# Reordering the attention-to-shared-expert tail across the tensor, scalar and vector queues, with a new order of the shared up-projections over PSUM banks

A Trainium2 kernel in raw Bass, reviewed for correctness before it was run.

## The reference

~~~python
import numpy as np
import jax
import jax.numpy as jnp
def _softmax(x, axis=-1):
    return jax.nn.softmax(x, axis=axis)
def _gelu(x):
    return jax.nn.gelu(x, approximate=True)
def _silu(x):
    return jax.nn.silu(x)
def _sigmoid(x):
    return jax.nn.sigmoid(x)
def _layernorm(x, axis=-1, eps=1e-05):
    m = jnp.mean(x, axis=axis, keepdims=True)
    v = jnp.var(x, axis=axis, keepdims=True)
    return (x - m) / jnp.sqrt(v + eps)
def _scatter_add(tgt, idx, src, axis=0):
    return tgt.at[idx].add(src)
def _segment_sum(src, seg, n):
    return jax.ops.segment_sum(src, seg, n)
kernel_name = 'mk_pixart_resid_d1_seqx_r8_116e7c'
def setup_inputs(seed: int=0):
    np.random.seed(seed)
    _w = jnp.asarray
    def _rec_inputs():
        import jax
        import jax.numpy as jnp
        _rk = jax.random.key(seed)
        x = -0.0002928 + 1 * jax.random.normal(jax.random.fold_in(_rk, 1), (8, 128, 256), jnp.float32)
        _lenS = 128 - jax.random.randint(jax.random.fold_in(_rk, 7), (8,), 0, max(1, 128 // 4) + 1, jnp.int32)
        _lenS2 = 128 - jax.random.randint(jax.random.fold_in(_rk, 8), (8,), 0, max(1, 128 // 4) + 1, jnp.int32)
        _ctx_2048P = jax.random.normal(jax.random.fold_in(_rk, 11), (8, 16, 256), jnp.float32)
        _ctx_2048c = jax.random.dirichlet(jax.random.fold_in(_rk, 511), 0.3 * jnp.ones((16,), jnp.float32), (8, 128))
        _ctx_2048t = jnp.einsum('bsk,bkd->bsd', _ctx_2048c, _ctx_2048P)
        _ctx_2048t = _ctx_2048t * jax.lax.rsqrt(jnp.mean(jnp.square(_ctx_2048t)) + 1e-12) * 0.953939
        ctx_2048 = -1.39393e-06 + 0.999914 * (_ctx_2048t + 0.3 * jax.random.normal(jax.random.fold_in(_rk, 611), (8, 128, 256), jnp.float32))
        itok_B_779_1933 = jax.random.randint(jax.random.fold_in(_rk, 12), (8,), 779, 1934, jnp.int32)
        return (x, ctx_2048, itok_B_779_1933)
    x, ctx_2048, itok_B_779_1933 = _rec_inputs()
    def _L0_xcond_setup():
        import jax, jax.numpy as jnp
        import numpy as np
        NUM_HEADS = 8
        HEAD_DIM = 64
        AVG_K_LENGTH = 20
        SCALE = 1.0 / (HEAD_DIM ** 0.5 * float(np.log(AVG_K_LENGTH)))
        key = jax.random.key(seed)
        k1, k2, k3, k4 = jax.random.split(key, 4)
        B, HD, LQ, LK = (4, NUM_HEADS * HEAD_DIM, 256, 256)
        q = jax.random.normal(k1, (B, HD, LQ), dtype=jnp.float32)
        k = jax.random.normal(k2, (B, HD, LK), dtype=jnp.float32)
        v = jax.random.normal(k3, (B, HD, LK), dtype=jnp.float32)
        k_length = jax.random.randint(k4, (B,), 64, LK + 1, dtype=jnp.int32)
        return {'q': q, 'k': k, 'v': v, 'k_length': k_length}
    _L0_xcond_all = _L0_xcond_setup()
    _L0_xcond_in = {k: v for k, v in _L0_xcond_all.items() if k in ()}
    del _L0_xcond_all
    def _L0_ffn_setup():
        import jax, jax.numpy as jnp
        import numpy as np
        B, S, D = (4, 256, 256)
        E = 8
        H = 352
        CAP_F = 1.0
        def _moe(x, Wg, W1, W3, W2, sw1, sw3, sw2):
            b, sl, d = x.shape
            T = b * sl
            C = int(CAP_F * T / E)
            xt = x.reshape(T, d)
            probs = jax.nn.softmax(xt @ Wg, axis=-1)
            eidx = jnp.argmax(probs, axis=-1)
            gate = jnp.take_along_axis(probs, eidx[:, None], 1)[:, 0]
            oh = jax.nn.one_hot(eidx, E, dtype=jnp.int32)
            pos = (jnp.cumsum(oh, axis=0) * oh).sum(-1) - 1
            keep = pos < C
            flat = jnp.where(keep, eidx * C + pos, E * C)
            xd = jnp.zeros((E * C, d), x.dtype).at[flat].set(xt, mode='drop')
            xd = xd.reshape(E, C, d)
            h = jax.nn.silu(jnp.einsum('ecd,edh->ech', xd, W1)) * jnp.einsum('ecd,edh->ech', xd, W3)
            oe = jnp.einsum('ech,ehd->ecd', h, W2).reshape(E * C, d)
            out = jnp.take(oe, jnp.minimum(flat, E * C - 1), axis=0)
            out = out * (gate * keep.astype(x.dtype))[:, None]
            shared = jax.nn.silu(xt @ sw1) * (xt @ sw3) @ sw2
            return (out + shared).reshape(b, sl, d)
        key = jax.random.key(seed)
        ks = jax.random.split(key, 8)
        s = lambda fan: 1.0 / np.sqrt(fan)
        return {'x': jax.random.normal(ks[0], (B, S, D), jnp.float32), 'Wg': jax.random.normal(ks[1], (D, E), jnp.float32) * s(D), 'W1': jax.random.normal(ks[2], (E, D, H), jnp.float32) * s(D), 'W3': jax.random.normal(ks[3], (E, D, H), jnp.float32) * s(D), 'W2': jax.random.normal(ks[4], (E, H, D), jnp.float32) * s(H), 'sw1': jax.random.normal(ks[5], (D, H), jnp.float32) * s(D), 'sw3': jax.random.normal(ks[6], (D, H), jnp.float32) * s(D), 'sw2': jax.random.normal(ks[7], (H, D), jnp.float32) * s(H)}
    _L0_ffn_all = _L0_ffn_setup()
    _L0_ffn_in = {k: v for k, v in _L0_ffn_all.items() if k in ('Wg', 'W1', 'W3', 'W2', 'sw1', 'sw3', 'sw2')}
    del _L0_ffn_all
    return {'x': x, 'ctx_2048': ctx_2048, 'itok_B_779_1933': itok_B_779_1933, 'L0_ffn_Wg': _L0_ffn_in['Wg'], 'L0_ffn_W1': _L0_ffn_in['W1'], 'L0_ffn_W3': _L0_ffn_in['W3'], 'L0_ffn_W2': _L0_ffn_in['W2'], 'L0_ffn_sw1': _L0_ffn_in['sw1'], 'L0_ffn_sw3': _L0_ffn_in['sw3'], 'L0_ffn_sw2': _L0_ffn_in['sw2']}
def reference(x, ctx_2048, itok_B_779_1933, L0_ffn_Wg, L0_ffn_W1, L0_ffn_W3, L0_ffn_W2, L0_ffn_sw1, L0_ffn_sw3, L0_ffn_sw2):
    import jax
    import jax.numpy as jnp
    def _L0_xcond_ref(q, k, v, k_length):
        import jax, jax.numpy as jnp
        import numpy as np
        NUM_HEADS = 8
        HEAD_DIM = 64
        AVG_K_LENGTH = 20
        SCALE = 1.0 / (HEAD_DIM ** 0.5 * float(np.log(AVG_K_LENGTH)))
        b, hd, lq = q.shape
        lk = k.shape[-1]
        d = hd // NUM_HEADS
        qh = q.reshape(b, NUM_HEADS, d, lq)
        kh = k.reshape(b, NUM_HEADS, d, lk)
        vh = v.reshape(b, NUM_HEADS, d, lk)
        s = SCALE * jnp.log(k_length.astype(jnp.float32))[:, None, None, None]
        attn = jnp.einsum('bhdq,bhdk->bhqk', qh, kh)
        attn = jax.nn.softmax(s * attn, axis=-1)
        out = jnp.einsum('bhqk,bhdk->bhdq', attn, vh)
        return out.reshape(b, hd, lq)
    def _L0_ffn_ref(x, Wg, W1, W3, W2, sw1, sw3, sw2):
        import jax, jax.numpy as jnp
        import numpy as np
        B, S, D = (4, 256, 256)
        E = 8
        H = 352
        CAP_F = 1.0
        def _moe(x, Wg, W1, W3, W2, sw1, sw3, sw2):
            b, sl, d = x.shape
            T = b * sl
            C = int(CAP_F * T / E)
            xt = x.reshape(T, d)
            probs = jax.nn.softmax(xt @ Wg, axis=-1)
            eidx = jnp.argmax(probs, axis=-1)
            gate = jnp.take_along_axis(probs, eidx[:, None], 1)[:, 0]
            oh = jax.nn.one_hot(eidx, E, dtype=jnp.int32)
            pos = (jnp.cumsum(oh, axis=0) * oh).sum(-1) - 1
            keep = pos < C
            flat = jnp.where(keep, eidx * C + pos, E * C)
            xd = jnp.zeros((E * C, d), x.dtype).at[flat].set(xt, mode='drop')
            xd = xd.reshape(E, C, d)
            h = jax.nn.silu(jnp.einsum('ecd,edh->ech', xd, W1)) * jnp.einsum('ecd,edh->ech', xd, W3)
            oe = jnp.einsum('ech,ehd->ecd', h, W2).reshape(E * C, d)
            out = jnp.take(oe, jnp.minimum(flat, E * C - 1), axis=0)
            out = out * (gate * keep.astype(x.dtype))[:, None]
            shared = jax.nn.silu(xt @ sw1) * (xt @ sw3) @ sw2
            return (out + shared).reshape(b, sl, d)
        return _moe(x, Wg, W1, W3, W2, sw1, sw3, sw2)
    x = x + _L0_xcond_ref(_layernorm(x, axis=-1), ctx_2048, ctx_2048, itok_B_779_1933)
    x = x + _L0_ffn_ref(_layernorm(x, axis=-1), L0_ffn_Wg, L0_ffn_W1, L0_ffn_W3, L0_ffn_W2, L0_ffn_sw1, L0_ffn_sw3, L0_ffn_sw2)
    return x
_drawn_inputs = setup_inputs
def setup_inputs(seed=0):
    import zlib
    import numpy as np
    out = dict(_drawn_inputs(seed))
    spreads = {}
    factors = {}
    for name, (base, spread) in spreads.items():
        noise = np.random.default_rng([zlib.crc32(name.encode()), seed]).standard_normal(out[name].shape)
        drawn = base * np.exp(spread * noise) if base else spread * noise
        out[name] = jnp.asarray(drawn.astype(out[name].dtype))
    for name, factor in factors.items():
        out[name] = (out[name] * factor).astype(out[name].dtype)
    return out
~~~

## The kernel before

This version passed the check below.

Parts that the change does not touch are left out, as marked.

~~~python
from contextlib import ExitStack
import concourse.bass as bass
import numpy as np
from concourse import mybir
F32 = mybir.dt.float32
F32R = mybir.dt.float32r
BF16 = mybir.dt.bfloat16
I32 = mybir.dt.int32
U32 = mybir.dt.uint32
ALU = mybir.AluOpType
ACT = mybir.ActivationFunctionType
AX_X = mybir.AxisListType.X
P = 128
B, D = 8, 256
H, HD = 8, 16
NH = B * H
NG = NH // 4
E, C, F = 8, 128, 352
DC = D // P
FC = 3
FL = F - 2 * P
SCALE = 1.0 / (64 ** 0.5 * float(np.log(20)))
EPS = 1e-5
HEADS = (0, 2, 5, 7, 1, 3, 4, 6)
ROWS = 32
NS = 3
NPT = 3
LAG = 7
TURNS = NH // 2
FIRST = 12
UNREAD_FIRST = 13
UNREAD = {0: 2, 2: 2, 4: 4, 6: 3, 7: 2, 8: 2, 9: 2}
CHUNKS = ((0, 1), (1, 2), (2, 4), (4, 6), (6, B))
EAGER = 2
LATE = {2: 3, 3: 7, 4: 14}
IDENT, TRI, ECOL, NUMBER = 0, P, 2 * P, 2 * P + B * E
OWN, SHIFT = NUMBER + B, NUMBER + B + 2
CONST_COLS = SHIFT + 2
WG = E
S1, S3, S2 = 0, DC * (F + WG), DC * (F + WG) + DC * F
SCOLS = S2 + FC * D
W1, W3, W2 = 0, DC * F, 2 * DC * F
WCOLS = W2 + FC * D
UP_HALVES = ((W1, W3), (W3, W2))
UP_PIECES = [(n * F, (n + 1) * F) for n in range(2 * DC)]
EXPERT_SPLIT = TURNS
NW = 5
DW = D + 2
NO_TOKEN = 4 * B * P
LOADS = ((0, 1), (1, 2), (2, 4), (4, E))
END = TURNS + LAG
def turns(offset, *last):
    return [4 * b + offset for b in range(B - len(last))] + [END + n for n in last]
WEIGH = [(2 * m + LAG + 3, 2 * m + LAG + 4) for m in range(NG - 1)] + [(END, END)]
OUT_COPY, OUT_TURN, OUT_SCALE = turns(LAG + 6, 1), turns(LAG + 7, 4), turns(LAG + 7, 5)
OUT_BACK, OUT_ADD = turns(LAG + 8, 6), turns(LAG + 8, 7)
SHIFTED = 5
def tokens_at(shifted, offset, last):
    return shifted + [4 * b + offset for b in range(SHIFTED, B - 1)] + [END + last]
STATS = tokens_at([4 * b + LAG + 9 for b in range(SHIFTED)], LAG + 8, 7)
TRSTD = tokens_at([4 * b + LAG + 10 for b in range(SHIFTED)], LAG + 9, 8)
TNORM = tokens_at([4 * b + LAG + 11 for b in range(SHIFTED)], LAG + 9, 9)
TTURN = [4 * b + LAG + 14 for b in range(SHIFTED - 1)] + [TURNS + 4, END + 1, END + 2]
THI, TLOW = TTURN, TTURN
STEADY = TURNS + 1
FOURS = 2 * (STEADY - LAG)
FOURS_BANKS = ((0, 1, 2, 4), (5, 3, 0, 1), (2, 4, 5, 3))
def shifted_bank(n):
    return NS + n % NS if n < FOURS else FOURS_BANKS[(n - FOURS) // 4][(n - FOURS) % 4]
def banks_last_head(n):
    return next((k for k in range(n - 1, -1, -1) if shifted_bank(k) == shifted_bank(n)), None)
SHARED_SPLIT = 14
SHARED_PIECES = [(n * SCOLS // 6, (n + 1) * SCOLS // 6) for n in range(6)]
VALUES = [2 * n for n in range(B // 2)]
MROW = [4 * b + 4 for b in range(B)]
X_USERS = sorted((t, kind, b) for kind, of in (("maxima", MROW), ("output", OUT_TURN), ("back", OUT_BACK),
                                               ("tokens", TTURN)) for b, t in enumerate(of))
ROUTE = ("lmax", "ldif", "cand", "first", "oh", "rec", "lsum", "ltwo", "gate", "cum", "pos", "past", "slot",
         "idx")
ROUTED = ((0, 4), (4, B))
HALF = B // 2
UPS = ((0, 2), (0, 0), (1, 2), (0, 1), (1, 0), (1, 1))
UP_BANK = (0, 1, 0, 2, 1, 2)
ROWS_OF = (P, P, FL)
def routed(part, step):
    return part * len(ROUTE) + ROUTE.index(step) + 1
def constants():
    c = np.zeros((P, CONST_COLS), np.float32)
    r = np.arange(P)
    c[r, IDENT + r] = 1.0
    c[:, TRI:TRI + P] = r[:, None] <= r[None, :]
    c[:, ECOL:NUMBER] = np.tile(E - np.arange(E), B)[None, :]
    c[:, NUMBER:OWN] = P * np.arange(B)[None, :] + r[:, None]
    for half in range(2):
        c[:, OWN + half] = r // HD % 2 == half
        c[:, SHIFT + half] = r % ROWS == HD * (1 - half)
    return c
def block_kernel(nc, x, ctx_in, lens, wg, w1, w3, w2, sw1, sw3, sw2, consts, out):
    with ExitStack() as es:
        def sb(name, shape, dt):
            return es.enter_context(nc.sbuf_tensor(name, shape, dt))
        def sem(name):
            return es.enter_context(nc.semaphore(name))
        xd_dram = nc.dram_tensor("expert_rows", [E * C, DW], F32, kind="Internal").ap()
        out_rows = out.rearrange("b p d -> (b p) d")
        cst = sb("cst", [P, CONST_COLS], F32)
        trib = sb("trib", [P, P], BF16)
        onesb = sb("onesb", [P, P], BF16)
        xs = sb("xs", [P, B, D], F32)
        rk = sb("rk", [P, B, DW], F32)
        st = sb("st", [P, B, 6], F32)
        mv = sb("mv", [P, B, 2], F32)
        lnv = sb("lnv", [P, B], F32)
        rstd = sb("rstd", [P, B], F32)
        rs = sb("rs", [P, B, 2], F32)
        mrs = sb("mrs", [P, B, 2], F32)
        leni = sb("leni", [P, B], I32)
        lenf = sb("lenf", [P, B], F32)
        lnlen = sb("lnlen", [P, B], F32)
        lnown = sb("lnown", [P, B, 2], F32)
        epst = sb("epst", [P, 1], F32)
        nm = sb("nm", [P, 2, 2, H], F32)
        mrow = sb("mrow", [H, 2, D], F32)
        rinv = sb("rinv", [P, 2, 2 * H], F32)
        att = sb("att", [P, 2, 2, P], F32)
        st2 = sb("st2", [P, B, 6], F32)
        mv2 = sb("mv2", [P, B, 2], F32)
        lnv2 = sb("lnv2", [P, B], F32)
        rstd2 = sb("rstd2", [P, B], F32)
        mrs2 = sb("mrs2", [P, B], F32)
# ... lines 131 to 156 left out
        with ExitStack() as attention:
            def attend(name, shape):
                return attention.enter_context(nc.sbuf_tensor(name, shape, F32))
# ... lines 160 to 182 left out
        bank = [es.enter_context(nc.psum_tensor(f"bank{i}", [P, 512], F32)) for i in range(8)]
        O, X = bank[6], bank[7]
# ... lines 185 to 304 left out
        def _(pool):
# ... lines 306 to 335 left out
            queries(1, 1)
            def token_norm(b):
                pool.wait_ge(x_rstd, b + 1)
                nc.gpsimd.tensor_scalar(mrs2[:, b:b + 1], mv2[:, b, 0:1], rstd2[:, b:b + 1], -1.0, ALU.mult,
# ... lines 340 to 361 left out
            for t in range(STEADY):
# ... lines 363 to 370 left out
                if t in TNORM[:B - 2]:
                    token_norm(TNORM.index(t))
                i, rest = divmod(t - SHARED_SPLIT, 3)
                if rest == 0 and 0 <= i < len(SHARED_PIECES):
# ... lines 375 to 377 left out
            for n in range(1, 6):
                split_expert(n)
            token_norm(B - 4)
            split_expert(6)
            split_expert(7)
            token_norm(B - 3)
            for n in range(8, 2 * len(UP_PIECES)):
                split_expert(n)
# ... lines 386 to 415 left out
        def _(dve):
# ... lines 417 to 479 left out
            def token_stats(b):
# ... lines 481 to 483 left out
                nc.vector.bn_aggr(mv2[:, b, :], st2[:, b, :]).then_inc(x_mv, 1)
            def token_norm(b):
                dve.wait_ge(x_rstd, b + 1)
                nc.vector.tensor_scalar(x2[:, b, 0:D], xs[:, b, :], mv2[:, b, 0:1], rstd2[:, b:b + 1],
                                        ALU.subtract, ALU.mult).then_inc(x2_made, 1)
            def low_tokens(b):
                dve.wait_ge(x_hi, b + 1)
                nc.vector.tensor_tensor(xlo[:, b].rearrange("p c t -> p (c t)"), (X if b < B - 1 else last_bank)[:, 0:D],
                                        xhi[:, b].rearrange("p c t -> p (c t)").bitcast(F32),
                                        ALU.subtract).then_inc(x_lo, 1)
            def choose(part):
                a, z = ROUTED[part]
                wide = [P, z - a, E]
# ... lines 497 to 525 left out
            def weigh_tokens(part):
# ... lines 527 to 534 left out
                nc.vector.reciprocal(x2[:, a:z, D + 1:DW], gate[:, a:z].unsqueeze(2)).then_inc(route, 1)
            def shared_hidden(k):
                rows = ROWS_OF[UPS[k][1]]
                dve.wait_ge(silu_done, k + 1)
                nc.vector.tensor_tensor(sig[k % 3][0:rows], u3_bank[UP_BANK[k]][0:rows, :], sig[k % 3][0:rows],
                                        ALU.mult).then_inc(h_made, 1)
            for t in range(STEADY):
# ... lines 542 to 553 left out
                for when, work in ((OUT_SCALE, scale_output), (OUT_ADD, add_attention), (STATS, token_stats),
                                     (TNORM[B - 2:], token_norm), (TLOW[:B - 2], low_tokens)):
                    if t in when:
                        work(when.index(t) + (B - 2 if work is token_norm else 0))
                if t == TURNS:
                    dve.wait_ge(v_turned, B // 2)
                    dve.wait_ge(k_eager, 2 * EAGER)
                    dve.wait_ge(k_made, 2 * (B - EAGER))
                    nc.vector.memset(lgt, 0.0).then_inc(lgt_set, 1)
            def shared_low(k):
                half, f = UPS[k]
                rows = ROWS_OF[f]
                dve.wait_ge(h_hi, k + 1)
                nc.vector.tensor_tensor(hTlo[0:rows, half, f], sig[k % 3][0:rows], hThi[0:rows, half, f].bitcast(F32),
                                        ALU.subtract).then_inc(h_lo, 1)
            def shared_add(b):
                dve.wait_ge(down_done, b + 1)
                nc.vector.tensor_tensor(xs[:, b, :], base_bank[b % len(base_bank)][:, 0:D], xs[:, b, :],
                                        ALU.add).then_inc(shared_added, 1)
            def expert_low(e, k):
                a, z = UP_HALVES[k]
                dve.wait_ge(ew_hi, 2 * (e - 2) + k + 1)
                nc.vector.tensor_tensor(elo[e % 4][:, a:z], wup[e][:, a:z], ehi[e % 4][:, a:z].bitcast(F32),
                                        ALU.subtract).then_inc(ew_lo, 1)
            def rows_low(e):
                dve.wait_ge(xe_hi, e + 1)
                if e >= 2:
                    dve.wait_ge(e_up, e - 1)
                rows_bank = ht_bank[e] if e < 2 else y_bank[e % 2]
                nc.vector.tensor_tensor(rlo[:, e % 2], rows_bank[:, 0:D], rhi[:, e % 2].bitcast(F32),
                                        ALU.subtract).then_inc(xe_lo, 1)
            def expert_hidden(e):
                dve.wait_ge(e_silu, e + 1)
                if e >= 2:
                    dve.wait_ge(eh_turned, e - 1)
                nc.vector.tensor_tensor(he[:, e % 2, 0:F], eu3_bank[e % 2][:, 0:F], sig[e % 2][:, 0:F],
                                        ALU.mult).then_inc(e_h, 1)
            def expert_out(e):
                dve.wait_ge(gathered[e], 16)
                dve.wait_ge(e_down, e + 1)
                nc.vector.scalar_tensor_tensor(res[:, e, :], y_bank[(e + 1) % 2][:, 0:D], xe[:, e, D + 1:DW],
                                               res[:, e, :], ALU.mult, ALU.add).then_inc(e_out, 1)
            low_tokens(3)
            scale_output(5)
            add_attention(5)
            token_stats(5)
            low_tokens(4)
            scale_output(6)
            add_attention(6)
            token_stats(6)
            low_tokens(5)
            token_norm(6)
            scale_output(B - 1)
            low_tokens(B - 2)
            add_attention(B - 1)
            token_stats(B - 1)
            dve.wait_ge(shifted, NH)
            nc.vector.memset(he[:, :, F:], 0.0).then_inc(hpad_set, 1)
            token_norm(B - 1)
            low_tokens(B - 1)
            shared_hidden(0)
            choose(0)
            shared_hidden(1)
            weigh_tokens(0)
            find_rows(0)
            shared_low(0)
            shared_low(1)
            shared_hidden(2)
            choose(1)
            shared_hidden(3)
            weigh_tokens(1)
            find_rows(1)
            shared_low(2)
            shared_low(3)
            shared_hidden(4)
            shared_low(4)
            shared_hidden(5)
            shared_add(0)
            shared_low(5)
            for b in range(1, B - 1):
                shared_add(b)
                if b in (3, 5):
                    expert_low(2, (b - 3) // 2)
            rows_low(0)
            shared_add(B - 1)
            rows_low(1)
            for e in range(E):
                expert_hidden(e)
                if e >= 2:
                    expert_out(e - 2)
                if e + 2 < E:
                    rows_low(e + 2)
                    if e >= 1:
                        expert_low(e + 2, 0)
                        expert_low(e + 2, 1)
            expert_out(E - 2)
            expert_out(E - 1)
        @block.scalar
        def _(act):
            for i in range(EAGER):
                act.dma_start(cs[:, i, :], ctx_in[i]).then_inc(ld_ctx[i], 16)
            nc.scalar.preload_act_table_set("natural_log_exp_and_others")
            act.wait_ge(eps_set, 1)
            def eager_keys(b):
                act.wait_ge(ld_ctx[b], 16)
                act.wait_ge(ld_cst, 16)
                for half in range(2):
                    nc.scalar.activation(kz[:, b, half, :], cs[:, b, :], ACT.Identity,
                                         scale=cst[:, OWN + half:OWN + half + 1],
                                         bias=cst[:, SHIFT + half:SHIFT + half + 1]).then_inc(k_eager, 1)
            def query_rstd(i):
                a, z = CHUNKS[i]
                act.wait_ge(q_mv, z)
                nc.scalar.activation(lnv[:, a:z], mv[:, a:z, 1], ACT.Ln, bias=epst[:, 0:1]).then_inc(q_ln, 1)
                act.wait_ge(q_ln, i + 1)
                nc.scalar.activation(rstd[:, a:z], lnv[:, a:z], ACT.Exp, scale=-0.5).then_inc(q_rstd, 1)
            def values(n):
                act.wait_ge(v_turned, n + 1)
                if n == 0:
                    act.wait_ge(ones_set, 2)
                nc.scalar.copy(vext[:, 2 * n:2 * n + 2, :, :, 0:HD].rearrange("p b c h d -> p (b c) h d"),
                               O[:].rearrange("p (n h d) -> p n h d", n=4, h=H)).then_inc(v_copied, 1)
            act.wait_ge(len_f, 1)
            nc.scalar.activation(lnlen[:], lenf[:], ACT.Ln).then_inc(len_ln, 1)
            def maxima_rows(b):
                act.wait_ge(nm_turned, b + 1)
# ... lines 680 to 682 left out
            def exponentials(n):
# ... lines 684 to 687 left out
                nc.scalar.activation(pt[:, g % NPT, n % 4, :], bank[shifted_bank(n)][:], ACT.Exp).then_inc(exped, 1)
            def copy_output(b):
                act.wait_ge(valued, 2 * b + 2)
                if b >= 2:
# ... lines 692 to 698 left out
            def high_tokens(b):
                act.wait_ge(x_turned, b + 1)
                nc.scalar.copy(xhi[:, b].rearrange("p c t -> p (c t)"),
                               (X if b < B - 1 else last_bank)[:, 0:D]).then_inc(x_hi, 1)
            def half_tanh(part):
                a, z = ROUTED[part]
                act.wait_ge(route, routed(part, "ldif"))
                nc.scalar.activation(ltan[:, a:z, :], ldif[:, a:z, :], ACT.Tanh, scale=0.5).then_inc(route_tanh, 1)
                act.wait_ge(route_tanh, 2 * part + 1)
                nc.scalar.activation(lden[:, a:z, :], ltan[:, a:z, :], ACT.Copy, scale=-1.0, bias=1.0).then_inc(route_tanh, 1)
            def shared_silu(k):
                rows = ROWS_OF[UPS[k][1]]
                act.wait_ge(up_done, k + 1)
                if k >= 3:
                    act.wait_ge(h_lo, k - 2)
                nc.scalar.activation(sig[k % 3][0:rows], u1_bank[UP_BANK[k]][0:rows, :], ACT.Silu).then_inc(silu_done, 1)
            def shared_logits(half):
                act.wait_ge(up_done, UPS.index((half, 2)) + 1)
                act.wait_ge(lgt_set, 1)
                if half:
                    act.wait_ge(lg_turned, half)
                nc.scalar.copy(lgt[FL:FL + E], u1_bank[0][FL:FL + E, :]).then_inc(lg_copied, 1)
            def shared_high(k):
                half, f = UPS[k]
                rows = ROWS_OF[f]
                act.wait_ge(h_made, k + 1)
                if k == 0:
                    act.wait_ge(valued, NG)
                nc.scalar.copy(hThi[0:rows, half, f], sig[k % 3][0:rows]).then_inc(h_hi, 1)
            def eager_queries(b):
                act.wait_ge(q_shift, chunk_of[b] + 1)
                nc.scalar.activation(qz[:, b, 0, :], xs[:, b, :], ACT.Identity, scale=rs[:, b, 0:1],
                                     bias=mrs[:, b, 0:1]).then_inc(q_eager, 1)
            query_rstd(0)
            eager_keys(0)
            query_rstd(1)
            eager_keys(1)
            for t in range(STEADY):
                if t == 1:
                    eager_queries(1)
                if t == MROW[0]:
                    maxima_rows(0)
                for i, begin in LATE.items():
                    if t == begin + 1:
                        query_rstd(i)
                if t in VALUES:
                    values(VALUES.index(t))
                if t in OUT_COPY:
                    copy_output(OUT_COPY.index(t))
                if 0 <= t - LAG < TURNS:
                    exponentials(2 * (t - LAG))
                if t in MROW[1:]:
                    maxima_rows(MROW.index(t))
                if t in THI[:B - 2]:
                    high_tokens(THI.index(t))
                if 0 <= t - LAG < TURNS:
                    exponentials(2 * (t - LAG) + 1)
                if t in TRSTD:
                    token_rstd(TRSTD.index(t))
            copy_output(5)
            exponentials(52)
            high_tokens(3)
            exponentials(53)
            exponentials(54)
            exponentials(55)
            token_rstd(4)
            exponentials(56)
            exponentials(57)
            copy_output(6)
            high_tokens(4)
            exponentials(58)
            exponentials(59)
            token_rstd(5)
            for n in range(60, NH):
                exponentials(n)
            token_rstd(6)
            high_tokens(5)
            copy_output(B - 1)
            def expert_high(e, k):
                a, z = UP_HALVES[k]
                act.wait_ge(ld_w[e], 32)
                if e < 4:
                    act.wait_ge(up_done, len(UPS))
                else:
                    act.wait_ge(e_up, e - 3)
                nc.scalar.copy(ehi[e % 4][:, a:z], wup[e][:, a:z]).then_inc(ew_hi, 1)
            def expert_rows(e):
                act.wait_ge(xe_turned, e + 1)
                if e >= 2:
                    act.wait_ge(e_up, e - 1)
                rows_bank = ht_bank[e] if e < 2 else y_bank[e % 2]
                nc.scalar.copy(rhi[:, e % 2], rows_bank[:, 0:D]).then_inc(xe_hi, 1)
            def expert_hT(e):
                act.wait_ge(eh_turned, e + 1)
                if e >= 2:
                    act.wait_ge(e_down, e - 1)
                nc.scalar.copy(hTe[:, e % 2, :], ht_bank[e % 2][:, 0:FC * P]).then_inc(eh_copied, 1)
            def expert_silu(e):
                act.wait_ge(e_up, e + 1)
                if e >= 2:
                    act.wait_ge(e_h, e - 1)
                else:
                    act.wait_ge(h_lo, len(UPS))
                nc.scalar.activation(sig[e % 2][:, 0:F], eu1_bank[e % 2][:, 0:F], ACT.Silu).then_inc(e_silu, 1)
            high_tokens(B - 2)
            shared_logits(0)
            token_rstd(B - 1)
            nc.scalar.preload_act_table_set("silu_and_others")
            high_tokens(B - 1)
            shared_silu(0)
            shared_silu(1)
            shared_high(0)
            half_tanh(0)
            shared_high(1)
            shared_logits(1)
            shared_silu(2)
            shared_silu(3)
            shared_high(2)
            half_tanh(1)
            shared_high(3)
            shared_silu(4)
            shared_high(4)
            shared_silu(5)
            shared_high(5)
            expert_high(2, 0)
            expert_high(2, 1)
            expert_rows(0)
            expert_rows(1)
            for e in range(E):
                expert_silu(e)
                if 1 <= e < E - 2:
                    expert_high(e + 2, 0)
                if e >= 1:
                    expert_hT(e - 1)
                if e + 2 < E:
                    expert_rows(e + 2)
                    if e >= 1:
                        expert_high(e + 2, 1)
            expert_hT(E - 1)
        @block.tensor
        def _(pe):
            ident = cst[:, IDENT:IDENT + P]
            pe.wait_ge(ones_set, 1)
            def x_free(kind, b):
                n = next(i for i, u in enumerate(X_USERS) if u[1:] == (kind, b))
                if n:
                    _, last, k = X_USERS[n - 1]
                    pe.wait_ge({"maxima": nm_row, "output": scaled, "back": added, "tokens": x_lo}[last], k + 1)
            def unread_rows(n):
                for _ in range(n):
                    nc.tensor.matmul(X[:].rearrange("p (n c) -> p n c", c=P), onesb[:],
                                     onesb[:].unsqueeze(1).broadcast_to([P, 4, P]), start=True, stop=True)
            def unread(t):
                if t in (4, 6, 7):
                    pe.wait_ge(nm_row, 1)
                if t == 9:
                    pe.wait_ge(nm_row, 2)
                unread_rows(UNREAD.get(t, 0))
            unread_rows(UNREAD_FIRST)
            def turn_values(n):
                if n == 0:
                    pe.wait_ge(ld_cst, 16)
                else:
                    pe.wait_ge(v_copied, n)
                for b in range(2 * n, 2 * n + 2):
                    pe.wait_ge(ld_ctx[chunk_of[b]], 16)
                    for c in range(2):
                        k = 2 * (b % 2) + c
                        mm = nc.tensor.transpose(O[:, k * P:(k + 1) * P], cs[:, b, c * P:(c + 1) * P], ident)
                mm.then_inc(v_turned, 1)
# ... lines 869 to 921 left out
                    g, j = divmod(h, 4)
                    mm = nc.tensor.matmul(O[32 * j:32 * j + 32, g * D:(g + 1) * D], vext[:, b, c, h, :],
                                          pt[:, m % NPT, i, c * D:(c + 1) * D],
                                          start=(c == 0), stop=(c == 1), skip_group_check=True)
                if c == 1:
                    mm.then_inc(valued, 1)
            def turn_output(b):
                pe.wait_ge(o_copied, b + 1)
                if b < B - 1:
                    x_free("output", b)
                to = X if b < B - 1 else last_bank
                for u in range(2):
                    for g in range(2):
                        mm = nc.tensor.transpose(to[:, (2 * u + g) * P:(2 * u + g + 1) * P],
                                                 osum[:, b % 2, g * D + u * P:g * D + (u + 1) * P], ident)
                mm.then_inc(o_turned, 1)
            def turn_back(b):
                if b < B - 1:
                    x_free("back", b)
                else:
                    pe.wait_ge(scaled, B)
                to = back if b < B - 1 else last_back
                for u in range(2):
                    mm = nc.tensor.transpose(to[:, u * P:(u + 1) * P], att[:, b % 2, u, :], ident)
                mm.then_inc(o_back, 1)
            def turn_tokens(b):
                pe.wait_ge(x2_made, b + 1)
                if b < B - 1:
                    x_free("tokens", b)
                else:
                    pe.wait_ge(added, B)
                to = X if b < B - 1 else last_bank
                for c in range(DC):
                    mm = nc.tensor.transpose(to[:, c * P:(c + 1) * P], x2[:, b, c * P:(c + 1) * P], ident)
                mm.then_inc(x_turned, 1)
            def weights(t, base, width, c, n):
                return t[:, base + c * width:base + c * width + n]
            def shared_up(k, c):
                half, f = UPS[k]
                if c == 0:
                    pe.wait_ge(x_lo, HALF * (half + 1))
                    if k == 0:
                        pe.wait_ge(maxed, NH)
                        pe.wait_ge(exped, 1 + max(n for n in range(NH) if shifted_bank(n) in (0, 1)))
                        pe.wait_ge(s_lo, len(SHARED_PIECES))
                    if k == 1:
                        pe.wait_ge(exped, NH)
                    if k == 2:
                        pe.wait_ge(lg_copied, 1)
                    if UP_BANK[k] in UP_BANK[:k]:
                        pe.wait_ge(h_made, max(i for i in range(k) if UP_BANK[i] == UP_BANK[k]) + 1)
                n1, n3 = ROWS_OF[f] + (WG if f == 2 else 0), ROWS_OF[f]
                u1, u3 = (of[UP_BANK[k]][0:n, :].rearrange("p (b t) -> p b t", b=HALF)
                          for of, n in ((u1_bank, n1), (u3_bank, n3)))
                for xpart, parts in ((xhi, (shi, slo)), (xlo, (shi,))):
                    tokens = xpart[:, HALF * half:HALF * (half + 1), c, :]
                    for part in parts:
                        a, z = (c == 0 and xpart is xhi and part is shi), (c == DC - 1 and xpart is xlo)
                        nc.tensor.matmul(u1, weights(part, S1 + f * P, F + WG, c, n1), tokens, start=a, stop=z)
                        mm = nc.tensor.matmul(u3, weights(part, S3 + f * P, F, c, n3), tokens, start=a, stop=z)
                if c == DC - 1:
                    mm.then_inc(up_done, 1)
            def turn_logits(half):
                pe.wait_ge(lg_copied, half + 1)
                if half == 0:
                    pe.wait_ge(x_lo, B - 1)
                for b in range(HALF):
                    mm = nc.tensor.transpose(X[:, b * P:(b + 1) * P], lgt[:, b * P:(b + 1) * P], ident)
                mm.then_inc(lg_turned, 1)
            def count_tokens(part):
                a, z = ROUTED[part]
                pe.wait_ge(route, routed(part, "oh"))
                if part == 0:
                    pe.wait_ge(ones_set, 2)
                    pe.wait_ge(cst_copied, 1)
                    pe.wait_ge(x_lo, B)
                else:
                    pe.wait_ge(route, routed(part - 1, "cum"))
                nc.tensor.matmul(counts[:, E * a:E * z], trib[:], oh[:, a:z, :].rearrange("p b e -> p (b e)"),
                                 start=True, stop=False, skip_group_check=True)
                for b in range(z - 1):
                    n = max(a, b + 1)
                    mm = nc.tensor.matmul(counts[:, E * n:E * z].rearrange("p (b e) -> p b e", e=E),
                                          onesb[:], oh[:, b:b + 1, :].broadcast_to([P, z - n, E]),
                                          start=False, stop=(b == z - 2), skip_group_check=True)
                mm.then_inc(pos_done, 1)
            for t in range(STEADY):
                for m in range(NG):
                    for c in range(2):
                        if t == WEIGH[m][c]:
                            weigh_values(m, c)
                if t < LAG and t % 2 == 0:
                    first_half, heads = range(2), range(2 * t, min(2 * t + 4, 2 * LAG))
                    if t == 0:
                        for u in range(2):
# ... lines 1017 to 1042 left out
            def shared_down(b):
                half, j = divmod(b, HALF)
                if b == 0:
                    pe.wait_ge(h_lo, UPS.index((0, 1)) + 1)
                    pe.wait_ge(h_made, UPS.index((1, 2)) + 1)
                    pe.wait_ge(lg_copied, 2)
                if b == HALF:
                    pe.wait_ge(h_lo, len(UPS))
                if b == 3:
                    pe.wait_ge(route, routed(1, "cum"))
# ... lines 1053 to 1063 left out
            def turn_rows(e):
                pe.wait_ge(ld_xe[next(i for i, (a, z) in enumerate(LOADS) if a <= e < z)], 16)
                if e == 0:
                    pe.wait_ge(h_made, len(UPS))
                    pe.wait_ge(route, routed(len(ROUTED) - 1, "idx"))
                if e == 2:
# ... lines 1070 to 1092 left out
                        nc.tensor.matmul(eu1_bank[e % 2][:, 0:F], lhs, weights(part, W1, F, c, F), start=a, stop=z)
                        mm = nc.tensor.matmul(eu3_bank[e % 2][:, 0:F], lhs, weights(part, W3, F, c, F),
                                              start=a, stop=z)
                mm.then_inc(e_up, 1)
            def turn_expert_hidden(e):
                pe.wait_ge(e_h, e + 1)
                if e == 0:
                    pe.wait_ge(hpad_set, 1)
                if e >= 2:
                    pe.wait_ge(eh_copied, e - 1)
                for c in range(FC):
                    mm = nc.tensor.transpose(ht_bank[e % 2][:, c * P:(c + 1) * P], he[:, e % 2, c * P:(c + 1) * P],
                                             ident)
                mm.then_inc(eh_turned, 1)
            def expert_down(e):
                pe.wait_ge(eh_copied, e + 1)
                pe.wait_ge(ld_w2[e], 16 * FC)
                if e + 3 < E:
                    pe.wait_ge(xe_lo, e + 4)
                else:
                    pe.wait_ge(e_out, e - 1)
                for c in range(FC):
                    rows = P if c < 2 else FL
                    mm = nc.tensor.matmul(y_bank[(e + 1) % 2][:, 0:D], hTe[0:rows, e % 2, c * P:(c + 1) * P],
                                          down_at[e][c][0:rows],
                                          start=(c == 0), stop=(c == FC - 1))
                mm.then_inc(e_down, 1)
            weigh_values(11, 1)
            four_shifted(52)
            turn_tokens(3)
            weigh_values(12, 0)
            weigh_values(12, 1)
            turn_output(5)
            four_shifted(56)
            turn_back(5)
            weigh_values(13, 0)
            weigh_values(13, 1)
            turn_tokens(4)
            four_shifted(60)
            turn_output(6)
            weigh_values(14, 0)
            weigh_values(14, 1)
            shared_up(0, 0)
            turn_back(6)
            weigh_values(15, 0)
            weigh_values(15, 1)
            turn_tokens(5)
            turn_output(B - 1)
            shared_up(0, 1)
            turn_tokens(6)
            turn_back(B - 1)
            shared_up(1, 0)
            shared_up(1, 1)
            turn_tokens(B - 1)
            turn_logits(0)
            shared_up(3, 0)
            shared_up(2, 0)
            count_tokens(0)
            shared_up(2, 1)
            shared_up(3, 1)
            turn_logits(1)
            shared_up(4, 0)
            count_tokens(1)
            shared_up(4, 1)
            shared_up(5, 0)
            shared_up(5, 1)
            for b in range(B - 1):
                shared_down(b)
            turn_rows(0)
            shared_down(B - 1)
            turn_rows(1)
            for e in range(E):
                expert_up(e)
                if e >= 2:
                    expert_down(e - 2)
                if e >= 1:
                    turn_expert_hidden(e - 1)
                if e + 2 < E:
                    turn_rows(e + 2)
            turn_expert_hidden(E - 1)
            expert_down(E - 2)
            expert_down(E - 1)
def kernel(x, ctx_2048, itok_B_779_1933, L0_ffn_Wg, L0_ffn_W1, L0_ffn_W3, L0_ffn_W2, L0_ffn_sw1, L0_ffn_sw3,
           L0_ffn_sw2):
    import concourse.bacc as bacc
    from concourse.bass_utils import run_bass_kernel_spmd
    given = {
        "x": x, "ctx": ctx_2048, "lens": itok_B_779_1933, "wg": L0_ffn_Wg, "w1": L0_ffn_W1, "w3": L0_ffn_W3,
        "w2": L0_ffn_W2, "sw1": L0_ffn_sw1, "sw3": L0_ffn_sw3, "sw2": L0_ffn_sw2, "consts": constants(),
    }
    nc = bacc.Bacc("TRN2", target_bir_lowering=False, num_devices=1)
    arrays, args = {}, []
    for name, a in given.items():
        a = np.ascontiguousarray(a)
        arrays[f"in_{name}"] = a
        args.append(nc.dram_tensor(f"in_{name}", a.shape, mybir.dt.from_np(a.dtype), kind="ExternalInput").ap())
    out = nc.dram_tensor("out", (B, P, D), F32, kind="ExternalOutput").ap()
    block_kernel(nc, *args, out)
    r = run_bass_kernel_spmd(nc, [arrays], core_ids=[0])
    return r.results[0]["out"]
~~~

## The change

The change tightens the stretch where the last attention batches drain and the shared expert, routing and token transposes begin. `UPS` and `UP_BANK` now visit the three bank pairs as 0, 1, 2, 0, 1, 2, so all three up-projections of the first token half run before a bank is reused. The queue orders on PE, ACT and DVE are rearranged to match: the last output copy, the normalisation of batch 6, the first logits and the first routing step move earlier. SiLU, product and hi/lo splits are interleaved so that each engine finds ready work. The arithmetic is meant to stay the same.

~~~diff
--- before.py
+++ after.py
@@ -78,10 +78,10 @@
 ROUTE = ("lmax", "ldif", "cand", "first", "oh", "rec", "lsum", "ltwo", "gate", "cum", "pos", "past", "slot",
          "idx")
 ROUTED = ((0, 4), (4, B))
 HALF = B // 2
-UPS = ((0, 2), (0, 0), (1, 2), (0, 1), (1, 0), (1, 1))
-UP_BANK = (0, 1, 0, 2, 1, 2)
+UPS = ((0, 2), (0, 0), (0, 1), (1, 2), (1, 0), (1, 1))
+UP_BANK = (0, 1, 2, 0, 1, 2)
 ROWS_OF = (P, P, FL)
 def routed(part, step):
     return part * len(ROUTE) + ROUTE.index(step) + 1
 def constants():
@@ -600,37 +600,37 @@
             low_tokens(4)
             scale_output(6)
             add_attention(6)
             token_stats(6)
+            token_norm(6)
             low_tokens(5)
-            token_norm(6)
             scale_output(B - 1)
             low_tokens(B - 2)
             add_attention(B - 1)
             token_stats(B - 1)
             dve.wait_ge(shifted, NH)
             nc.vector.memset(he[:, :, F:], 0.0).then_inc(hpad_set, 1)
+            choose(0)
             token_norm(B - 1)
+            shared_hidden(0)
             low_tokens(B - 1)
-            shared_hidden(0)
-            choose(0)
-            shared_hidden(1)
             weigh_tokens(0)
             find_rows(0)
+            shared_hidden(1)
             shared_low(0)
+            shared_hidden(2)
             shared_low(1)
-            shared_hidden(2)
+            shared_hidden(3)
             choose(1)
-            shared_hidden(3)
             weigh_tokens(1)
             find_rows(1)
             shared_low(2)
             shared_low(3)
             shared_hidden(4)
+            shared_hidden(5)
             shared_low(4)
-            shared_hidden(5)
+            shared_low(5)
             shared_add(0)
-            shared_low(5)
             for b in range(1, B - 1):
                 shared_add(b)
                 if b in (3, 5):
                     expert_low(2, (b - 3) // 2)
@@ -770,11 +770,11 @@
             exponentials(59)
             token_rstd(5)
             for n in range(60, NH):
                 exponentials(n)
+            copy_output(B - 1)
             token_rstd(6)
             high_tokens(5)
-            copy_output(B - 1)
             def expert_high(e, k):
                 a, z = UP_HALVES[k]
                 act.wait_ge(ld_w[e], 32)
                 if e < 4:
@@ -803,23 +803,23 @@
             high_tokens(B - 2)
             shared_logits(0)
             token_rstd(B - 1)
             nc.scalar.preload_act_table_set("silu_and_others")
+            shared_silu(0)
             high_tokens(B - 1)
-            shared_silu(0)
+            half_tanh(0)
             shared_silu(1)
             shared_high(0)
-            half_tanh(0)
+            shared_silu(2)
             shared_high(1)
             shared_logits(1)
-            shared_silu(2)
             shared_silu(3)
             shared_high(2)
             half_tanh(1)
             shared_high(3)
             shared_silu(4)
+            shared_silu(5)
             shared_high(4)
-            shared_silu(5)
             shared_high(5)
             expert_high(2, 0)
             expert_high(2, 1)
             expert_rows(0)
@@ -965,9 +965,9 @@
                         pe.wait_ge(exped, 1 + max(n for n in range(NH) if shifted_bank(n) in (0, 1)))
                         pe.wait_ge(s_lo, len(SHARED_PIECES))
                     if k == 1:
                         pe.wait_ge(exped, NH)
-                    if k == 2:
+                    if k == 3:
                         pe.wait_ge(lg_copied, 1)
                     if UP_BANK[k] in UP_BANK[:k]:
                         pe.wait_ge(h_made, max(i for i in range(k) if UP_BANK[i] == UP_BANK[k]) + 1)
                 n1, n3 = ROWS_OF[f] + (WG if f == 2 else 0), ROWS_OF[f]
@@ -1136,25 +1136,25 @@
             turn_back(6)
             weigh_values(15, 0)
             weigh_values(15, 1)
             turn_tokens(5)
+            shared_up(0, 1)
             turn_output(B - 1)
-            shared_up(0, 1)
             turn_tokens(6)
+            shared_up(1, 0)
             turn_back(B - 1)
-            shared_up(1, 0)
+            turn_logits(0)
             shared_up(1, 1)
+            shared_up(2, 0)
             turn_tokens(B - 1)
-            turn_logits(0)
+            shared_up(2, 1)
+            count_tokens(0)
             shared_up(3, 0)
-            shared_up(2, 0)
-            count_tokens(0)
-            shared_up(2, 1)
             shared_up(3, 1)
+            shared_up(4, 0)
             turn_logits(1)
-            shared_up(4, 0)
+            shared_up(4, 1)
             count_tokens(1)
-            shared_up(4, 1)
             shared_up(5, 0)
             shared_up(5, 1)
             for b in range(B - 1):
                 shared_down(b)
~~~

## The check

The check is the build for the chip, then a run in the instruction-level simulator with its race detector on. The run must end, and the outputs must be finite and agree with the reference within bounds. The ways it can end:

A. it passes
B. a data race: two accesses to the same memory (SBUF, PSUM or DRAM) that nothing orders, a PSUM bank conflict among them
C. a semaphore race: a wait that different increments can meet, or an increment or clear that is not ordered with a wait and can change what the wait sees
D. deadlock or hang: instructions wait on each other for ever, whether the build finds the cycle, the simulator stops, or the run times out
E. NaN or inf turns up in an output or on the way
F. wrong values: finite, but they differ from the reference by more than the check allows
G. a read of memory that was never written or still holds another tile's data, or an access out of bounds
H. the build refuses the kernel: no space, an operand or instruction that the hardware rules do not allow, or a check of the builder such as low-precision accumulation
I. the chip stops the program with an error

## The review, before the run

**PSUM banks of the up-projections.** With `UP_BANK = (0, 1, 2, 0, 1, 2)` the reuse waits become `h_made >= 1, 2, 3` for k = 3, 4, 5, which match the previous users. Bank pair 0 also carries the logits. The `lg_copied` wait moved to k == 3, the first reuse of that pair, so it is right. Pair 2 is now first written at k = 2, after k = 1 waited for `exped` to reach `NH`. `shared_down(0)` derives `h_lo >= 3` and `h_made >= 4` from `UPS.index`, and also waits for `lg_copied >= 2`. These cover the first half's hidden rows and the last use of pair 0.

**X and the last bank.** PE still uses X in the order of `X_USERS`: back 6, tokens 5, tokens 6, then logits. `turn_logits(0)` waits for `x_lo >= 7`. `turn_logits(1)` overwrites X after `count_tokens(0)` waited for `oh` of part 0, so `choose(0)` has finished reading. Output 7, back 7, tokens 7 and counts are chained by `scaled`, `added` and `x_lo >= B`. The declaration of `last_bank` is not shown, but these waits fit `last_bank` being O.

**Deadlock.**
- `choose(0)` now precedes `token_norm(7)` on DVE, and PE has `turn_logits(0)` before `turn_tokens(7)`, so this is consistent.
- ACT `copy_output(7)` needs `valued >= 16`. PE reaches that after `turn_back(6)`, which needs `scale_output(6)`, and that is earlier on DVE.
- `shared_silu(5)` needs `h_lo >= 3`. `shared_low(2)` precedes `shared_hidden(4)`, so it is met.
- `shared_logits(1)` needs `up_done >= 4`, and PE has `shared_up(3, 1)` before `turn_logits(1)`.

No cycle found.

**`sig` reuse.** `shared_silu(3)`, `(4)` and `(5)` wait for `h_lo >= 1, 2, 3`, which match `sig[k % 3]`. The `route` order on DVE is still part 0 then part 1, so its numbers hold.

**`x2_made`, the least trusted place.** PE waits with `pe.wait_ge(x2_made, b + 1)` for every batch. Pool runs `token_norm` for batches 0 to 5, the last by `token_norm(B - 3)`. DVE runs batches 6 and 7, with `.then_inc(x2_made, 1)`. DVE supplies only two increments, so the first six must come from Pool. One counter therefore has two producers, and it is sound only if Pool's sixth increment comes before DVE's first.

Before the change DVE ran `low_tokens(5)` and then `token_norm(6)`. `low_tokens(5)` waits for `x_hi >= 6`, which needs `high_tokens(5)`, then `x_turned >= 6`, then PE's `turn_tokens(5)`, which waits for `x2_made >= 6`. That chain put Pool's batch 5 before DVE's batch 6.

The new order is `token_norm(6)`, then `low_tokens(5)`. What precedes `token_norm(6)` now:
- `low_tokens(4)` proves only `x2_made >= 5`.
- `add_attention(6)` follows `turn_back(6)`, which PE issues before `turn_tokens(5)`.
- `x_rstd >= 7` comes from ACT `token_rstd(6)`, queued behind `copy_output(7)`, which needs `weigh_values(15, 1)`. PE issues that before `turn_tokens(5)` too.
- ACT's `high_tokens(5)` comes after `token_rstd(6)`, so it gives no order.

Pool's batch 5 waits for `x_rstd >= 6` and sits behind `split_expert(6)` and `(7)`. Nothing visible links its completion to DVE.

So with `x2_made` at 5, either Pool's batch 5 or DVE's batch 6 can raise it to 6 and release `turn_tokens(5)`. In the second case PE transposes `x2[:, 5]` before Pool has written it. Pool may well be early in simulated time, but no wait enforces it. A detector that works on ordering should report the semaphore first. A separate counter for DVE's batches, or the old order, would close it.

**Numerics.** The operations are the same, and tanh and SiLU still follow the table preload.

Chances: A 13%, B 9%, C 70%, D 3%, E 1%, F 2%, G 1%, H 1%, I 0%.

Forecast: C

## The result

The version failed with a semaphore race.

~~~text
SemaphoreRace: DVE (I-686) increments semaphore 187:x2_made from 6 to 7 and is not ordered after PE (I-2136)'s wait for it >= 6, which can be met by Pool (I-296) (incremented it to 6) and also by this update: on hardware the wait may pass after either.
~~~

## The repair

A later version passed the same check. Against the failing version:

~~~diff
--- before.py
+++ after.py
@@ -595,20 +595,20 @@
                                                res[:, e, :], ALU.mult, ALU.add).then_inc(e_out, 1)
             low_tokens(3)
             scale_output(5)
             add_attention(5)
             token_stats(5)
             low_tokens(4)
             scale_output(6)
             add_attention(6)
             token_stats(6)
+            low_tokens(5)
             token_norm(6)
-            low_tokens(5)
             scale_output(B - 1)
             low_tokens(B - 2)
             add_attention(B - 1)
             token_stats(B - 1)
             dve.wait_ge(shifted, NH)
             nc.vector.memset(he[:, :, F:], 0.0).then_inc(hpad_set, 1)
             choose(0)
             token_norm(B - 1)
             shared_hidden(0)
~~~

## Why

**The counter.** PE releases each token transpose with `pe.wait_ge(x2_made, b + 1)`. Two engines raise `x2_made`.

Pool normalises batches 0 to 5. The values of `TNORM[:B - 2]` are 18, 22, 26, 30, 34 and 36. The loop stops at t = 32, so it handles batches 0 to 3. `token_norm(B - 4)` and `token_norm(B - 3)` then handle 4 and 5.

DVE normalises batches 6 and 7. The values of `TNORM[B - 2:]` are 40 and END + 9 = 48, so neither falls inside its loop. The printed tail calls are the only two.

The counter does not say who raised it. `turn_tokens(5)` waits for 6 and means Pool's sixth increment. The wait means that only if DVE's first increment cannot arrive early.

**What held it back before.** DVE ran `low_tokens(5)` and then `token_norm(6)`. `low_tokens(5)` has `dve.wait_ge(x_hi, b + 1)`, that is 6. The sixth `x_hi` comes from ACT's `high_tokens(5)`, which waits for `x_turned` at 6. The sixth `x_turned` comes from PE's `turn_tokens(5)`, after its wait for `x2_made` at 6. DVE's first increment therefore came after PE's wait had passed.

**What the change removed.** It put `token_norm(6)` ahead of `low_tokens(5)`. The waits that still precede it do not replace the chain:
- `low_tokens(4)` shows only that `turn_tokens(4)` has run, so the counter had reached 5.
- `add_attention(6)` depends on `turn_back(6)`, which PE issues before `turn_tokens(5)`.
- The wait for `x_rstd` at 7 depends on `token_rstd(6)`. ACT queues that after `copy_output(B - 1)`, which needs `weigh_values(15, 1)`, also before `turn_tokens(5)` on PE.

**The message.** PE's wait for 6 is `turn_tokens(5)`, by `b + 1`. The DVE update from 6 to 7 is `token_norm(6)`: the other DVE increment, `token_norm(B - 1)`, stands after `low_tokens(5)` and is thus ordered after that wait. In the simulated run Pool was sixth and DVE seventh, the intended order. The objection is that nothing forces it. At a count of 5, DVE could supply the sixth increment and PE would transpose `x2[:, 5]` before Pool had finished writing it.

**The repair.** It moves `low_tokens(5)` back above `token_norm(6)` and changes nothing else. That restores the chain through `x_hi`, `x_turned` and `x2_made`. It is a cure, since the order is then carried by real waits. The later version passed.

The repair leaves in place the new `UPS` and `UP_BANK`, the moved `lg_copied` wait, the earlier `choose(0)`, and all PE and ACT reorderings. None of them causes this failure. ACT already had `token_rstd(6)` before `high_tokens(5)` in the version that passed.

**Not settled.** The run does not show whether the bad order would occur with any real timing, nor whether the detector would also have named a data race on `x2`. A separate counter for DVE's batches should work too; not run.

## On a chip

It could do harm: if Pool's batch 5 finished after DVE's batch 6, PE could transpose unfinished rows of `x2[:, 5]`, giving wrong values or garbage with no error. This rests on the code and on the Trainium skill's "Trainium Architecture — The Big Picture", which states that engines run in parallel and are ordered only by semaphores. The simulated run took the good order, and nothing shown says how often a chip would take the other.

## The review in hindsight

The forecast and the cause were right. The deciding step was to note "One counter therefore has two producers" and then to ask which wait kept DVE's first increment behind the sixth.

The review traced the old order through `x_hi`, `x_turned` and `x2_made`, and then checked each wait left in front of `token_norm(6)`. It found that `low_tokens(4)`, `add_attention(6)` and `x_rstd` all hang on PE work issued before `turn_tokens(5)`.

It offered the old order as one remedy, and the repair that passed is exactly that. Its clearance of the other reorderings is borne out too, since the repaired version keeps them all.

## What to carry to other kernels

When a change reorders an engine's queue, list every semaphore raised by more than one engine. For each wait that is meant for one producer's increments, find the chain that keeps the other producer's increments from meeting it. A neighbouring operation that looks unrelated may carry that chain through its own wait, as `low_tokens(5)` did here. A simulated run in the intended order does not show that the order is enforced.
